# A change to a kernel

A Trainium2 kernel in raw Bass. Each change is traced through the code before it is run; then its result is given, and at the end why.

## The inputs

From the reference program:

~~~python
kernel_name = 'mk_xattn_ffn_d1_seqx_r4_1a51a3'
~~~

The reference program's inputs, by name, type and shape:

~~~text
x: float32 [4, 512, 512]
ctx_2048: float32 [4, 512, 512]
L0_xattn_Wh: float32 [4, 128, 128]
L0_xattn_wg_w: float32 [512, 512]
L0_xattn_wo_w: float32 [512, 512]
L0_xattn_gn_gamma: float32 [512]
L0_xattn_gn_beta: float32 [512]
L0_ffn_Wg: float32 [16, 512]
L0_ffn_W1: float32 [16, 352, 512]
L0_ffn_W3: float32 [16, 352, 512]
L0_ffn_W2: float32 [16, 512, 352]
L0_ffn_Ws1: float32 [704, 512]
L0_ffn_Ws3: float32 [704, 512]
L0_ffn_Ws2: float32 [512, 704]
~~~

## The kernel

This version passes the check below. Parts that the changes do not touch are left out, as marked.

~~~python
from contextlib import ExitStack
import concourse.bass as bass
from concourse import mybir
ALU = mybir.AluOpType
ACT = mybir.ActivationFunctionType
F32 = mybir.dt.float32
F32R = mybir.dt.float32r
BF16 = mybir.dt.bfloat16
I32 = mybir.dt.int32
U32 = mybir.dt.uint32
AX = mybir.AxisListType.X
P = 128
B, S, D = 4, 512, 512
H, HD = 4, 128
KT = D // P
ST = S // P
Q = 32
NQ = P // Q
TOK = B * S
NT = TOK // P
E, G, TOPG, TOPK = 16, 4, 2, 4
EG = E // G
INTER = 352
IC = 3
N_SHARED = 2
XR = 4
XG = 4
GR = 4
NW = E + N_SHARED
W13 = KT * 2 * INTER
WCOL = W13 + IC * D
NR = TOK * TOPK // P + E
NRP = NR + 4
PIECE = 2 * WCOL // NT
LN_EPS, GN_EPS = 1e-5, 1e-3
SENTINEL = -9.0
C_ID, C_UP, C_ONE = 0, 128, 256
C_IOTA, C_CAP, C_LT, C_LG, C_TILE, C_KDEC = 384, 400, 416, 672, 688, 768
C_EPS = 784
C_ALL = 786
HC_W, HC_WT = TOK, TOK + HD
HCOL = TOK + 2 * HD
AT_OFF = [0, 512, 896, 1152]
AT_COL = 1280
def pipeline(eng, tiles, parts, ramp=2, ring=2, each_pass=None):
    most = max(a for a, _ in parts)
    least = min(a for a, _ in parts)
    lo = min(max(0, ramp - least), tiles)
    hi = max(lo, tiles - max(0, most))
    hi -= (hi - lo) % ring
    def peeled(s):
        for ahead, fn in parts:
            t = s + ahead
            if 0 <= t < tiles:
                fn(t, t % ring, t // ring)
    for s in range(-max(0, most), lo):
        peeled(s)
    with eng.Fori(0, (hi - lo) // ring) as j:
        if each_pass:
            each_pass(j)
        for u in range(ring):
            for ahead, fn in parts:
                t = lo + u + ahead
                fn(ring * j + t, t % ring, j + t // ring)
    for s in range(hi, tiles - min(0, least)):
        peeled(s)
def xattn_moe(nc, x, heads, wg, wo, gn, wr, wexp, tables, qdecay, out):
    outer = ExitStack()
    with outer:
        def psum(name, shape, dt):
            return outer.enter_context(nc.psum_tensor(name, shape, dt))
        def sem(name):
            return outer.enter_context(nc.semaphore(name))
        def keep(name, shape, dt):
            return outer.enter_context(nc.sbuf_tensor(name, shape, dt))
# ... lines 76 to 79 left out
        x1 = res[:, :].rearrange("p (t n) -> p t n", t=NT)
        raw = keep("raw", [P, 2, WCOL], F32)
# ... lines 82 to 84 left out
        with ExitStack() as front:
            wg_hi = front.enter_context(nc.sbuf_tensor("wg_hi", [P, KT, D], F32R))
            wg_lo = front.enter_context(nc.sbuf_tensor("wg_lo", [P, KT, D], F32R))
        with ExitStack() as early:
            def sb1(name, shape, dt):
                return early.enter_context(nc.sbuf_tensor(name, shape, dt))
# ... lines 91 to 104 left out
        with ExitStack() as front:
            xn_hi = front.enter_context(nc.sbuf_tensor("xn_hi", [P, 2, KT, P], F32R))
            xn_lo = front.enter_context(nc.sbuf_tensor("xn_lo", [P, 2, KT, P], F32R))
        with ExitStack() as mid:
            def sb2(name, shape, dt):
                return mid.enter_context(nc.sbuf_tensor(name, shape, dt))
# ... lines 111 to 126 left out
        def sb3(name, shape, dt):
            return keep(name, shape, dt)
# ... lines 129 to 132 left out
        hx = sb3("hx", [P, IC * P], F32)
        hhi = sb3("hhi", [P, IC * P], F32R)
        hlo = sb3("hlo", [P, IC * P], F32R)
        ysb = sb3("ysb", [P, 2, D], F32)
        scat = sb3("scat", [P, XR, D], F32)
        gath = raw[:, :, :].rearrange("p a n -> p (a n)")[:, 0:GR * TOPK * D].rearrange("p (r k n) -> p r k n", r=GR, k=TOPK)
        osb = sb3("osb", [P, 2, D], F32)
        rmax = sb3("rmax", [P, 2, NT], F32)
        score = sb3("score", [P, NT, E], F32)
        gsc = sb3("gsc", [P, NT, G], F32)
        gcmp = sb3("gcmp", [P, 2, NT, G * G], F32)
        gkeep = sb3("gkeep", [P, NT, G], F32)
        masked = sb3("masked", [P, NT, E], F32)
        top8 = sb3("top8", [P, NT, 8], F32)
# ... lines 147 to 151 left out
        tcmp = sb3("tcmp", [P, E * E], F32)
        ntile = sb3("ntile", [P, 2, E], F32)
        slot = sb3("slot", [P, NT * E], F32)
        pick = sb3("pick", [P, NT, TOPK * E], F32)
        slotf = sb3("slotf", [P, NT * TOPK], F32)
        sloti = sb3("sloti", [P, NT * TOPK], I32)
        slotc = sb3("slotc", [P, XR, TOPK], I32)
        ecmp = sb3("ecmp", [1, NR, E], F32)
        tabf = sb3("tabf", [1, NRP + E], F32)
        order = sb3("order", [1, NRP + E], I32)
        packf = sb3("packf", [1, NR // XG], F32)
        packed = sb3("packed", [1, NR // XG], I32)
        ps = psum("ps", [P, 8, 512], F32)
        gate_d = nc.dram_tensor("gate_d", [TOK, D], F32, kind="Internal").ap()
        xn_d = nc.dram_tensor("xn_d", [TOK, D], F32, kind="Internal").ap()
        xslot_d = nc.dram_tensor("xslot_d", [NR * P, D], F32, kind="Internal").ap()
        yslot_d = nc.dram_tensor("yslot_d", [NR * P, D], F32, kind="Internal").ap()
# ... lines 169 to 186 left out
        o_normed, o_gamma, o_beta, gated = (sem(n) for n in ("o_normed", "o_gamma", "o_beta", "gated"))
        a_tr, a_xT, a_mm = (sem(n) for n in ("a_tr", "a_xT", "a_mm"))
        x1_ready, l_stats, l_aggr, l_std, l_rstd, xn_ready = (sem(n) for n in ("x1_ready", "l_stats", "l_aggr", "l_std", "l_rstd", "xn_ready"))
        b_tr, b_xT, r_mm, r_ready = (sem(n) for n in ("b_tr", "b_xT", "r_mm", "r_ready"))
        xn_stored = [sem(f"xn_stored{p}") for p in range(2)]
        rt, rt_exp, rt_sel, rt_mm, rt_slots, rt_done = (sem(n) for n in ("rt", "rt_exp", "rt_sel", "rt_mm", "rt_slots", "rt_done"))
        raw_loaded = [sem(f"raw_loaded{p}") for p in range(2)]
        first_hi, first_lo, w_hi = (sem(n) for n in ("first_hi", "first_lo", "w_hi"))
        w13_ready, w2_ready = sem("w13_ready"), sem("w2_ready")
# ... lines 196 to 199 left out
        silu, h_ready, h_tr, h_hi, h_lo, h_pad = (sem(n) for n in ("silu", "h_ready", "h_tr", "h_hi", "h_lo", "h_pad"))
        mm2 = sem("mm2")
        y_out = sem("y_out")
        y_stored = [sem(f"y_stored{p}") for p in range(2)]
        scat_loaded = [sem(f"scat_loaded{r}") for r in range(XR)]
        scattered = [sem(f"scattered{r}") for r in range(XR)]
        slotc_ready = sem("slotc_ready")
        gathered = [sem(f"gathered{r}") for r in range(GR)]
        comb = sem("comb")
        out_stored = [sem(f"out_stored{p}") for p in range(2)]
        block = outer.enter_context(nc.Block())
        def hold(eng, sem, value):
            if type(value) is not int:
                value = eng.snap(eng.to_reg(value))
            eng.wait_ge(c_loaded, 16)
            eng.wait_ge(sem, value)
        def rows(dram, t):
            return dram[bass.ds(t * P, P), :]
        @block.sync
        def _(sp):
            sp.dma_start(xq[:, 0, :], rows(x, 0)).then_inc(x_loaded[0], 16)
            sp.dma_start(const[:, :], tables).then_inc(c_loaded, 16)
            sp.dma_start(xq[:, 1, :], rows(x, 1)).then_inc(x_loaded[1], 16)
            sp.dma_start(wg_sb[:, :, :], wg.rearrange("(k p) n -> p k n", p=P)).then_inc(w1_loaded, 16)
            def load_x(t, r, turn):
                if type(t) is int and t < 2:
                    return
                sp.wait_ge(s1_tr, t + 1)
                sp.dma_start(xq[:, r, :], rows(x, t)).then_inc(x_loaded[r], 16)
            def store_gate(t, r, turn):
                p = r % 2
                sp.wait_ge(s1_gate, 2 + t + 1)
                sp.dma_start(rows(gate_d, t), gate_out[:, p, :]).then_inc(gate_stored[p], 16)
            pipeline(sp, NT, [(3, load_x), (-1, store_gate)], ring=XR)
            sp.dma_start(wo_sb[:, :, :], wo.rearrange("(k p) n -> p k n", p=P)).then_inc(w3_loaded, 16)
            sp.dma_start(gn_sb[:, :, :], gn[None, :, :].to_broadcast([P, 2, D])).then_inc(w3_loaded, 16)
            sp.dma_start(wr_sb[:, :, :], wr.rearrange("(k p) n -> p k n", p=P)).then_inc(w3_loaded, 16)
            sp.wait_ge(zero_ready, 1)
            for c in range(NR // 8):
                sp.dma_start(xslot_d[c * 8 * P:(c + 1) * 8 * P, :].rearrange("(p r) n -> p r n", p=P),
                             zero[:, None, :].to_broadcast([P, 8, D])).then_inc(zeroed, 16)
            for p in range(2):
                sp.wait_ge(gate_stored[p], 16 * (NT // 2))
            def load_gate(t, p, half):
                if type(t) is not int or t >= 2:
                    sp.wait_ge(a_tr, t - 1)
                sp.dma_start(gin[:, p, :], rows(gate_d, t)).then_inc(gate_loaded[p], 16)
            def load_x3(t, p, half):
                if type(t) is not int or t >= 2:
                    sp.wait_ge(x1_ready, t - 1)
                sp.dma_start(xin[:, p, :], rows(x, t)).then_inc(x3_loaded[p], 16)
            def store_xn(t, p, half):
                sp.wait_ge(xn_ready, t + 1)
                sp.dma_start(rows(xn_d, t), xr[:, p, :]).then_inc(xn_stored[p], 16)
            pipeline(sp, NT, [(2, load_gate), (-1, store_xn), (1, load_x3)])
            for p in range(2):
                sp.wait_ge(xn_stored[p], 16 * (NT // 2))
            sp.wait_ge(r_ready, NT)
            def load_tile(base, src):
                def fn(t, r, turn):
                    sp.wait_ge(x_tr, base + t + 1)
                    blocks = rows(src, t).rearrange("(c i) (q n) -> i q c n", i=Q, q=NQ)
                    for q in range(NQ):
                        sp.dma_start(xg[q * Q:(q + 1) * Q, r, :].rearrange("i (c n) -> i c n", c=NQ),
                                     blocks[:, q, :, :]).then_inc(xg_loaded[r], 16)
                return fn
            def store_y(t, r, turn):
                p = r % 2
                sp.wait_ge(y_out, 2 + NT + t + 1)
                sp.dma_start(rows(yslot_d, t), ysb[:, p, :]).then_inc(y_stored[p], 16)
            def store_out(t, r, turn):
                p = r % 2
                sp.wait_ge(y_out, 2 + NT + NR + t + 1)
                sp.dma_start(rows(out, t), osb[:, p, :]).then_inc(out_stored[p], 16)
            pipeline(sp, NT, [(XG, load_tile(0, xn_d))], ring=XG)
            for r in range(XR):
                sp.wait_ge(scattered[r], 16 * TOPK * (NT // XR))
            pipeline(sp, NR, [(XG, load_tile(NT, xslot_d)), (-1, store_y)], ring=XG)
            pipeline(sp, NT, [(XG, load_tile(NT + NR, xn_d)), (-1, store_out)], ring=XG)
            for p in range(2):
                sp.wait_ge(out_stored[p], 16 * (NT // 2))
        @block.gpsimd
        def _(pool):
            def load_head(h):
                if h >= 2:
                    pool.wait_ge(s_mm, ST * (h - 1))
                pool.dma_start(head_in[:, h % 2, :], heads[h, :, :]).then_inc(head_loaded[h % 2], 16)
# ... lines 287 to 289 left out
            for h in range(2):
                pool.wait_ge(s1_tr, XR + 1 + 4 * h)
                load_head(h)
            pool.dma_start(qdec[:, :, :], qdecay[None, :, :].to_broadcast([P, H, S])).then_inc(qdec_loaded, 16)
            pool.wait_ge(s1_tr, XR + NT)
            for p in range(2):
                pool.dma_start(raw[:, p, :], wexp[p, :, :]).then_inc(raw_loaded[p], 16)
            def diagonals(h, p, half):
                for j in range(ST):
                    pool.wait_ge(at_max, ST * h + j + 1)
                    blk = at_sb[:, AT_OFF[j]:AT_OFF[j] + P]
                    pool.affine_select(out=blk, in_=blk, compare_op=ALU.is_ge, fill=0.0, base=0,
                                       pattern=[[1, P]], channel_multiplier=-1).then_inc(at_ready, 1)
# ... lines 303 to 306 left out
            def split(o, p, half, before):
                up, down = slice(0, W13), slice(W13, WCOL)
                hold(pool, raw_loaded[p], 16 * (half + 1))
                hold(pool, mm1, 2 + before)
                pool.tensor_copy(whi[:, p, up], raw[:, p, up]).then_inc(w_hi, 1)
                hold(pool, w_hi, 2 * o - 3)
                pool.tensor_tensor(wlo[:, p, up], raw[:, p, up], whi[:, p, up].bitcast(F32), ALU.subtract).then_inc(w13_ready, 1)
                hold(pool, mm2, before)
                pool.tensor_copy(whi[:, p, down], raw[:, p, down]).then_inc(w_hi, 1)
                hold(pool, w_hi, 2 * o - 2)
                pool.tensor_tensor(wlo[:, p, down], raw[:, p, down], whi[:, p, down].bitcast(F32), ALU.subtract).then_inc(w2_ready, 1)
            def next_raw(o, p):
                hold(pool, w13_ready, o + 1)
                hold(pool, w2_ready, o + 1)
                pool.dma_start(raw[:, p, :], wexp[bass.ds(o + 2, 1), :, :].rearrange("a p n -> p (a n)")).then_inc(raw_loaded[p], 16)
            def affine(t, p, half):
                hold(pool, o_normed, t + 1)
                pool.tensor_tensor(o_sb[:, bass.ds(t, 1), :], o_sb[:, bass.ds(t, 1), :], gn_sb[:, 0:1, :], ALU.mult).then_inc(o_gamma, 1)
                hold(pool, o_gamma, t + 1)
                pool.tensor_tensor(o_sb[:, bass.ds(t, 1), :], o_sb[:, bass.ds(t, 1), :], gn_sb[:, 1:2, :], ALU.add).then_inc(o_beta, 1)
            pool.wait_ge(w3_loaded, 48)
            pipeline(pool, NT, [(0, affine)], ramp=0)
            for o in range(2):
                pool.wait_ge(first_lo, NT)
                pool.dma_start(raw[:, o, :], wexp[o + 2, :, :]).then_inc(raw_loaded[o], 16)
            pool.wait_ge(rt_slots, 1)
            pool.wait_ge(zeroed, 16 * (NR // 8))
            def load_scat(t, r, turn):
                if type(t) is not int or t >= XR:
                    hold(pool, scattered[r], 16 * TOPK * turn)
                pool.dma_start(scat[:, r, :], rows(xn_d, t)).then_inc(scat_loaded[r], 16)
                pool.tensor_copy(slotc[:, r, :], sloti[:, bass.ds(t * TOPK, TOPK)]).then_inc(slotc_ready, 1)
            def scatter(t, r, turn):
                hold(pool, scat_loaded[r], 16 * (turn + 1))
                hold(pool, slotc_ready, t + 1)
                for k in range(TOPK):
                    pool.indirect_dma_start(
                        out=xslot_d, out_offset=bass.IndirectOffsetOnAxis(ap=slotc[:, r, k:k + 1], axis=0),
                        in_=scat[:, r, :], in_offset=None).then_inc(scattered[r], 16)
            pipeline(pool, NT, [(2, load_scat), (0, scatter)], ramp=XR, ring=XR)
            pool.wait_ge(rt_done, 1)
            def tiles_through(o):
                return pool.value_load(order[0:1, bass.ds(o + NRP - 2, 1)], min_val=NT, max_val=NT + NR)
            def set_and_next(o, p, half):
                split(o + 2, p, half + 1, tiles_through(o + 2))
                next_raw(o + 2, p)
            pipeline(pool, NW - 4, [(0, set_and_next)], ramp=0)
            for o in range(NW - 2, NW):
                split(o, o % 2, o // 2, tiles_through(o))
            for p in range(2):
                pool.wait_ge(y_stored[p], 16 * (NR // 2))
            def gather(t, r, turn):
                if type(t) is not int or t >= GR:
                    hold(pool, comb, TOPK * (t - GR + 1))
                pool.tensor_copy(slotc[:, r, :], sloti[:, bass.ds(t * TOPK, TOPK)]).then_inc(slotc_ready, 1)
                hold(pool, slotc_ready, NT + t + 1)
                for k in range(TOPK):
                    pool.indirect_dma_start(
                        out=gath[:, r, k, :], out_offset=None, in_=yslot_d,
                        in_offset=bass.IndirectOffsetOnAxis(ap=slotc[:, r, k:k + 1], axis=0)).then_inc(gathered[r], 16)
            pipeline(pool, NT, [(0, gather)], ramp=GR, ring=GR)
        @block.scalar
        def _(act):
            act.sem_inc(s1_gate, 2)
            act.sem_inc(y_out, 2)
            act.wait_ge(zero_ready, 1)
            act.activation(sd3[:, 0, 0:1], zero[:, 0:1], ACT.Sqrt).then_inc(warm, 1)
            act.wait_ge(c_loaded, 16)
            def wg_split():
                act.wait_ge(w1_loaded, 16)
                for k in range(KT):
                    act.activation(wg_hi[:, k, :], wg_sb[:, k, :], ACT.Copy).then_inc(wg_high, 1)
            def std_1(t, p, half):
                act.wait_ge(s1_aggr, t + 1)
                act.activation(sd1[:, p, 0:1], mv1[:, p, 1:2], ACT.Sqrt, bias=const[:, C_EPS:C_EPS + 1]).then_inc(s1_std, 1)
            def evac_1(t, p, half):
                act.wait_ge(s1_tr, XR + t + 1)
                act.wait_ge(s1_mm, t + 1)
                act.activation(xn_hi[:, p, :, :], ps[:, p, :], ACT.Copy).then_inc(s1_xT, 1)
            def keep_1(t, p, half):
                act.wait_ge(s1_xlo, t + 1)
                act.activation(xnT[:, :, bass.ds(t * P, P)], ps[:, p, :].rearrange("p (k n) -> p k n", k=KT), ACT.Copy).then_inc(s1_xnT, 1)
            def relu_1(t, p, half):
                act.wait_ge(s1_mm, 2 + t + 1)
                if type(t) is not int or t >= 2:
                    act.wait_ge(gate_stored[p], 16 * half)
                act.activation(gate_out[:, p, :], ps[:, 2 + p, :], ACT.Relu).then_inc(s1_gate, 1)
            def wg_first(t, p, half):
                if type(t) is int and t == 1:
                    wg_split()
# ... lines 397 to 418 left out
            def first_high(t, p, half):
                act.activation(whi_all[:, bass.ds(t * PIECE, PIECE)], raw_all[:, bass.ds(t * PIECE, PIECE)], ACT.Copy).then_inc(first_hi, 1)
            def evac_a(t, p, half):
                act.wait_ge(a_tr, t + 1)
                if type(t) is not int or t >= 2:
                    act.wait_ge(a_mm, t - 1)
                act.activation(xT[:, p, :, :], ps[:, p, :], ACT.Copy).then_inc(a_xT, 1)
            def evac_b(t, p, half):
                act.wait_ge(b_tr, t + 1)
                if type(t) is not int or t >= 2:
                    act.wait_ge(r_mm, t - 1)
                act.activation(xT2[:, p, :, :], ps[:, 4 + p, :], ACT.Copy).then_inc(b_xT, 1)
            def std_3(t, p, half):
                act.wait_ge(l_aggr, t + 1)
                act.activation(sd1[:, p, 0:1], mv1[:, p, 1:2], ACT.Sqrt, bias=const[:, C_EPS:C_EPS + 1]).then_inc(l_std, 1)
# ... lines 434 to 436 left out
            def silu_g(base):
                def fn(t, p, half):
                    act.wait_ge(mm1, 2 + base + t + 1)
                    act.wait_ge(h_ready, base + t)
                    act.activation(sg[:, :], ps[:, 2, 0:INTER], ACT.Silu).then_inc(silu, 1)
                return fn
            def x_high(base):
                def fn(t, p, half):
                    act.wait_ge(x_tr, XG + base + t + 1)
                    act.wait_ge(mm1, base + t + 1)
                    act.activation(xhi[:, p, :], ps[:, p, :], ACT.Copy).then_inc(x_hi, 1)
                return fn
            def h_high(base):
                def fn(t, p, half):
                    act.wait_ge(h_tr, base + t + 1)
                    act.wait_ge(mm2, base + t)
                    act.activation(hhi[:, :], ps[:, 4, 0:IC * P], ACT.Copy).then_inc(h_hi, 1)
                return fn
            def y_evac(t, p, half):
                act.wait_ge(mm2, NT + t + 1)
                if type(t) is not int or t >= 2:
                    act.wait_ge(y_stored[p], 16 * half)
                act.activation(ysb[:, p, :], ps[:, 5 + p, :], ACT.Copy).then_inc(y_out, 1)
            pipeline(act, NT, [(1, x_high(0)), (0, silu_g(0)), (0, h_high(0))])
            pipeline(act, NR, [(1, x_high(NT)), (0, silu_g(NT)), (-1, y_evac), (0, h_high(NT))])
            pipeline(act, NT, [(1, x_high(NT + NR)), (0, silu_g(NT + NR)), (0, h_high(NT + NR))])
        @block.tensor
        def _(pe):
            pe.sem_inc(s1_tr, XR)
            pe.sem_inc(s1_mm, 2)
            pe.sem_inc(mm1, 2)
            pe.wait_ge(c_loaded, 16)
            def transposes(dst, src, n, done):
                for k in range(n):
                    mm = pe.transpose(dst[:, k * P:(k + 1) * P], src[:, k * P:(k + 1) * P], ident)
                mm.then_inc(done, 1)
            def tr_1(t, r, turn):
                p = r % 2
                pe.wait_ge(s1_xn, t + 1)
                if type(t) is not int or t >= 2:
                    pe.wait_ge(s1_xlo, t - 1)
                    pe.wait_ge(s1_xnT, t - 1)
                transposes(ps[:, p, :], xq[:, r, :], KT, s1_tr)
            def gate_1(t, r, turn):
                p = r % 2
                pe.wait_ge(s1_xlo, t + 1)
# ... lines 483 to 535 left out
            def tr_a(t, p, half):
                pe.wait_ge(gated, t + 1)
                if type(t) is not int or t >= 2:
                    pe.wait_ge(a_xT, t - 1)
                transposes(ps[:, p, :], gin[:, p, :], KT, a_tr)
            def proj(t, p, half):
                pe.wait_ge(a_xT, t + 1)
                if type(t) is not int or t >= 2:
                    pe.wait_ge(x1_ready, t - 1)
                for k in range(KT):
                    mm = pe.matmul(ps[:, 2 + p, :], xT[:, p, k, :], wo_sb[:, k, :], start=(k == 0), stop=(k == KT - 1))
                mm.then_inc(a_mm, 1)
            def tr_b(t, p, half):
                pe.wait_ge(xn_ready, t + 1)
                if type(t) is not int or t >= 2:
                    pe.wait_ge(b_xT, t - 1)
                transposes(ps[:, 4 + p, :], xr[:, p, :], KT, b_tr)
            def router(t, p, half):
                pe.wait_ge(b_xT, t + 1)
                if type(t) is not int or t >= 2:
                    pe.wait_ge(r_ready, t - 1)
                for k in range(KT):
                    mm = pe.matmul(ps[:, 6 + p, 0:E], xT2[:, p, k, :], wr_sb[:, k, :], start=(k == 0), stop=(k == KT - 1))
                mm.then_inc(r_mm, 1)
            pipeline(pe, NT, [(1, tr_a), (0, proj), (-1, tr_b), (-2, router)])
            def route(t, r, turn):
                if type(t) is not int or t != 1:
                    return
                pe.wait_ge(rt_sel, 1)
                pe.wait_ge(cbf_ready, 1)
                pe.matmul(ps[:, 7, 0:NT * E], cbf[:, 0, :], sel[:, :], start=True, stop=False, skip_group_check=True)
                for d in range(1, NT):
                    pe.matmul(ps[:, 7, d * E:NT * E], cbf[:, 1, :], sel[:, 0:(NT - d) * E], start=False, stop=(d == NT - 1), skip_group_check=True)
                for i in range(NT):
                    mm = pe.matmul(ps[:, 7, NT * E:(NT + 1) * E], cbf[:, 1, :], sel[:, i * E:(i + 1) * E], start=(i == 0), stop=(i == NT - 1))
                mm.then_inc(rt_mm, 1)
            def up(base, which):
                def fn(t, r, turn):
                    p = r % 2
                    a, need = which(t, 2 + r)
                    pe.wait_ge(x_lo, base + t + 1)
                    pe.wait_ge(h_ready, base + t)
                    pe.wait_ge(w13_ready, need)
                    for m in range(2):
                        for k in range(KT):
                            c = (2 * k + m) * INTER
                            xh, xl = xhi[:, p, k * P:(k + 1) * P], xlo[:, p, k * P:(k + 1) * P]
                            wh, wl = whi[:, a, c:c + INTER], wlo[:, a, c:c + INTER]
                            pe.matmul(ps[:, 2 + m, 0:INTER], xh, wh, start=(k == 0), stop=False)
                            pe.matmul(ps[:, 2 + m, 0:INTER], xh, wl, start=False, stop=False)
                            mm = pe.matmul(ps[:, 2 + m, 0:INTER], xl, wh, start=False, stop=(k == KT - 1))
                    mm.then_inc(mm1, 1)
                return fn
            def down(base, which):
                def fn(t, r, turn):
                    p = r % 2
                    a, need = which(t, (r + 2) % XG)
                    pe.wait_ge(h_lo, base + t + 1)
                    pe.wait_ge(w2_ready, need)
                    pe.wait_ge(y_out, base + t + 1)
                    for k in range(IC):
                        c = W13 + k * D
                        hh, hl = hhi[:, k * P:(k + 1) * P], hlo[:, k * P:(k + 1) * P]
                        wh, wl = whi[:, a, c:c + D], wlo[:, a, c:c + D]
                        pe.matmul(ps[:, 5 + p, :], hh, wh, start=(k == 0), stop=False)
                        pe.matmul(ps[:, 5 + p, :], hh, wl, start=False, stop=False)
                        mm = pe.matmul(ps[:, 5 + p, :], hl, wh, start=False, stop=(k == IC - 1))
                    mm.then_inc(mm2, 1)
                return fn
            def tr_h(base):
                def fn(t, p, half):
                    pe.wait_ge(h_ready, base + t + 1)
                    pe.wait_ge(h_lo, base + t)
                    transposes(ps[:, 4, :], hx[:, :], IC, h_tr)
                return fn
            words = []
            def load_words(j):
                words[:] = [pe.value_load(packed[0:1, bass.ds(j + i, 1)], min_val=0, max_val=32 ** XG - 1) for i in range(2)]
            def routed(t, entry):
                if type(t) is int:
                    need = pe.value_load(order[0:1, t:t + 1], min_val=2, max_val=E + 1)
                else:
                    need = words[entry // XG] // 32 ** (entry % XG) % 32
                return bass.ds((need + 1) % 2, 1), need
            def phase(base, tiles, which, each_pass=None):
                extra = [(0, route)] if base == 0 else []
                pipeline(pe, tiles, extra + [(-1, down(base, which)), (0, tr_h(base)), (1, up(base, which))],
                         ring=XG, each_pass=each_pass)
            pe.wait_ge(h_pad, 1)
            pe.wait_ge(r_ready, NT)
            phase(0, NT, lambda t, place: (0, 1))
            pe.wait_ge(rt_done, 1)
            phase(NT, NR, routed, load_words)
            phase(NT + NR, NT, lambda t, place: (1, NW))
        @block.vector
        def _(dve):
            def norm_1(t, r, turn):
                p = r % 2
                hold(dve, x_loaded[r], 16 * (turn + 1))
                dve.bn_stats(st1[:, p, :], xq[:, r, :]).then_inc(s1_stats, 1)
                hold(dve, s1_stats, t + 1)
                dve.bn_aggr(mv1[:, p, :], st1[:, p, :]).then_inc(s1_aggr, 1)
                dve.wait_ge(s1_std, t + 1)
                dve.reciprocal(sd1[:, p, 1:2], sd1[:, p, 0:1]).then_inc(s1_rstd, 1)
                dve.wait_ge(s1_rstd, t + 1)
                dve.tensor_scalar(xq[:, r, :], xq[:, r, :], mv1[:, p, 0:1], sd1[:, p, 1:2], ALU.subtract, ALU.mult).then_inc(s1_xn, 1)
            def low_1(t, r, turn):
                p = r % 2
                dve.wait_ge(s1_xT, t + 1)
                if type(t) is not int or t >= 2:
                    dve.wait_ge(s1_mm, t + 1)
                dve.tensor_tensor(xn_lo[:, p, :, :], ps[:, p, :].rearrange("p (k n) -> p k n", k=KT),
                                  xn_hi[:, p, :, :].bitcast(F32), ALU.subtract).then_inc(s1_xlo, 1)
            def wg_rest(t, r, turn):
                if type(t) is int and t == 1:
                    for k in range(KT):
                        dve.wait_ge(wg_high, k + 1)
                        dve.tensor_tensor(wg_lo[:, k, :], wg_sb[:, k, :], wg_hi[:, k, :].bitcast(F32), ALU.subtract).then_inc(wg_low, 1)
# ... lines 654 to 695 left out
            def first_low(t, p, half):
                dve.wait_ge(first_hi, t + 1)
                at = bass.ds(t * PIECE, PIECE)
                dve.tensor_tensor(wlo_all[:, at], raw_all[:, at], whi_all[:, at].bitcast(F32), ALU.subtract).then_inc(first_lo, 1)
            def norm_o(t, p, half):
                dve.tensor_scalar(o_sb[:, bass.ds(t, 1), :], o_sb[:, bass.ds(t, 1), :], mv3[:, bass.ds(t, 1), 0],
                                  sd3[:, 1, bass.ds(t, 1)], ALU.subtract, ALU.mult).then_inc(o_normed, 1)
            def gate_o(t, p, half):
                dve.wait_ge(o_beta, t + 1)
                dve.wait_ge(gate_loaded[p], 16 * (half + 1))
                dve.tensor_tensor(gin[:, p:p + 1, :], gin[:, p:p + 1, :], o_sb[:, bass.ds(t, 1), :], ALU.mult).then_inc(gated, 1)
# ... lines 707 to 722 left out
            def keep_logits(t, p, half):
                dve.wait_ge(r_mm, t + 1)
                dve.tensor_copy(logits[:, bass.ds(t, 1), :], ps[:, 6 + p:7 + p, 0:E]).then_inc(r_ready, 1)
# ... lines 726 to 730 left out
            def step(ins):
                steps[0] += 1
                ins.then_inc(rt, 1)
                dve.wait_ge(rt, steps[0])
# ... lines 735 to 740 left out
            def h_mult(base):
                def fn(t, p, half):
                    dve.wait_ge(silu, base + t + 1)
                    dve.wait_ge(h_tr, base + t)
                    dve.tensor_tensor(hx[:, 0:INTER], ps[:, 3, 0:INTER], sg[:, :], ALU.mult).then_inc(h_ready, 1)
                return fn
            def x_turn(base):
                def fn(t, r, turn):
                    p = r % 2
                    dve.wait_ge(xg_loaded[r], 16 * NQ * (base // XG + turn + 1))
                    if base or type(t) is not int or t >= 2:
                        dve.wait_ge(x_lo, base + t - 1)
                    dve.transpose(ps[:, p, :], xg[:, r, :].rearrange("p (c k j) -> p k c j", c=NQ, k=KT)).then_inc(x_tr, 1)
                return fn
            def x_low(base):
                def fn(t, r, turn):
                    p = r % 2
                    dve.wait_ge(x_hi, base + t + 1)
                    dve.tensor_tensor(xlo[:, p, :], ps[:, p, :], xhi[:, p, :].bitcast(F32), ALU.subtract).then_inc(x_lo, 1)
                return fn
            def h_low(base):
                def fn(t, p, half):
                    dve.wait_ge(h_hi, base + t + 1)
                    dve.tensor_tensor(hlo[:, :], ps[:, 4, 0:IC * P], hhi[:, :].bitcast(F32), ALU.subtract).then_inc(h_lo, 1)
                return fn
            def add_shared(base):
              def fn(t, r, turn):
                p = r % 2
                dve.wait_ge(mm2, base + t + 1)
                dve.tensor_tensor(x1[:, bass.ds(t, 1), :], x1[:, bass.ds(t, 1), :], ps[:, 5 + p:6 + p, :], ALU.add).then_inc(y_out, 1)
              return fn
# ... lines 772 to 777 left out
            def r_scores():
                dve.wait_ge(rt_exp, 1)
                step(dve.tensor_reduce(rmax[:, 0, :], score[:, :, :], AX, ALU.add))
                step(dve.reciprocal(rmax[:, 1, :], rmax[:, 0, :]))
                step(dve.tensor_tensor(score[:, :, :], score[:, :, :], rmax[:, 1, :, None].to_broadcast([P, NT, E]), ALU.mult))
                step(dve.tensor_reduce(gsc[:, :, :], score[:, :, :].rearrange("p t (g e) -> p (t g) e", g=G), AX, ALU.max))
                step(dve.tensor_tensor(beats.rearrange("p t (g o) -> p t g o", g=G), other, mine, ALU.is_gt))
                step(dve.tensor_tensor(ties.rearrange("p t (g o) -> p t g o", g=G), other, mine, ALU.is_equal))
            def r_groups():
                step(dve.tensor_tensor(ties, ties, const[:, None, C_LG:C_LG + G * G].to_broadcast([P, NT, G * G]), ALU.mult))
                step(dve.tensor_tensor(beats, beats, ties, ALU.add))
                step(dve.tensor_reduce(gkeep[:, :, :], beats.rearrange("p t (g o) -> p (t g) o", g=G), AX, ALU.add))
                step(dve.tensor_scalar(gkeep[:, :, :], gkeep[:, :, :], TOPG - 0.5, -2.0, ALU.is_gt, ALU.mult))
                step(dve.tensor_tensor(masked[:, :, :].rearrange("p t (g e) -> p (t g) e", g=G),
                                       score[:, :, :].rearrange("p t (g e) -> p (t g) e", g=G),
                                       gkeep[:, :, :].rearrange("p t g -> p (t g)")[:, :, None].to_broadcast([P, NT * G, EG]), ALU.add))
                for t in range(NT):
                    last = dve.max(top8[:, t, :], masked[:, t, :])
                step(last)
            def r_experts():
                for t in range(NT):
                    last = dve.max_index(top8i[:, t, :], top8[:, t, :], masked[:, t, :])
                step(last)
                step(dve.tensor_copy(top8f[:, :, :], top8i[:, :, :]))
                step(dve.tensor_tensor(hot, top8f[:, :, 0:TOPK, None].to_broadcast([P, NT, TOPK, E]),
                                       const[:, None, None, C_IOTA:C_IOTA + E].to_broadcast([P, NT, TOPK, E]), ALU.is_equal))
                step(dve.tensor_reduce(self32[:, :, :], onehot[:, :, :].rearrange("p t (k e) -> p t e k", k=TOPK), AX, ALU.add))
                dve.tensor_copy(sel[:, :], self32[:, :, :].rearrange("p t e -> p (t e)")).then_inc(rt_sel, 1)
            def r_places():
# ... lines 807 to 814 left out
                step(dve.scalar_tensor_tensor(slot[:, :].rearrange("p (t e) -> p t e", t=NT), ntile[:, 1, None, :].to_broadcast([P, NT, E]),
                                              float(P), ps[:, 7, 0:NT * E].rearrange("p (t e) -> p t e", t=NT), ALU.mult, ALU.add))
            def r_slots():
                step(dve.tensor_tensor(pick[:, :, :].rearrange("p t (k e) -> p t k e", k=TOPK), hot,
                                       slot[:, :].rearrange("p (t e) -> p t e", t=NT)[:, :, None, :].to_broadcast([P, NT, TOPK, E]), ALU.mult))
                step(dve.tensor_reduce(slotf[:, :], pick[:, :, :].rearrange("p t (k e) -> p (t k) e", k=TOPK), AX, ALU.add))
                dve.tensor_copy(sloti[:, :], slotf[:, :]).then_inc(rt_slots, 1)
            def r_tables():
                step(dve.tensor_tensor(ntile[0:1, 0, :], ntile[0:1, 0, :], ntile[0:1, 1, :], ALU.add))
                step(dve.tensor_tensor(ecmp[:, :, :], ntile[0:1, 0, None, :].to_broadcast([1, NR, E]),
# ... lines 825 to 831 left out
                entry = [tabf[:, i:i + XG * (n - 1) + 1:XG] for i in range(2, 2 + XG)]
                step(dve.scalar_tensor_tensor(packf[:, :], entry[3], 32.0, entry[2], ALU.mult, ALU.add))
                step(dve.scalar_tensor_tensor(packf[:, :], packf[:, :], 32.0, entry[1], ALU.mult, ALU.add))
                step(dve.scalar_tensor_tensor(packf[:, :], packf[:, :], 32.0, entry[0], ALU.mult, ALU.add))
                dve.tensor_copy(packed[:, :], packf[:, :]).then_inc(rt_done, 1)
            def route(t, r, turn):
                if type(t) is int and t < 3:
                    for part in ((r_experts,), (r_places, r_slots), (r_tables,))[t]:
                        part()
            def combine(t, r, turn):
                dve.wait_ge(gathered[r], 16 * TOPK * (turn + 1))
                for k in range(TOPK):
                    if k:
                        dve.wait_ge(comb, TOPK * t + k)
                    dve.scalar_tensor_tensor(x1[:, bass.ds(t, 1), :], gath[:, r, k:k + 1, :], top8[:, bass.ds(t, 1), k],
                                             x1[:, bass.ds(t, 1), :], ALU.mult, ALU.add).then_inc(comb, 1)
            def finish(t, r, turn):
                p = r % 2
                dve.wait_ge(mm2, NT + NR + t + 1)
                dve.wait_ge(comb, TOPK * (t + 1))
                if type(t) is not int or t >= 2:
                    dve.wait_ge(out_stored[p], 16 * (GR // 2 * turn + r // 2))
                dve.tensor_tensor(osb[:, p:p + 1, :], x1[:, bass.ds(t, 1), :], ps[:, 5 + p:6 + p, :], ALU.add).then_inc(y_out, 1)
            r_scores()
            r_groups()
            pipeline(dve, NT, [(2, x_turn(0)), (1, x_low(0)), (0, h_mult(0)), (-1, add_shared(0)), (0, h_low(0)), (0, route)], ring=XG)
            pipeline(dve, NR, [(2, x_turn(NT)), (1, x_low(NT)), (0, h_mult(NT)), (0, h_low(NT))], ring=XG)
            pipeline(dve, NT, [(2, x_turn(NT + NR)), (1, x_low(NT + NR)), (0, h_mult(NT + NR)), (0, h_low(NT + NR)), (-1, combine), (-1, finish)], ring=GR)
def constants():
    import numpy as np
    c = np.zeros((P, C_ALL), np.float32)
    r = np.arange(P)
    c[:, C_ID:C_ID + P] = np.eye(P)
    c[:, C_UP:C_UP + P] = r[:, None] < r[None, :]
    c[:, C_ONE:C_ONE + P] = 1.0
    e = np.arange(E)
    c[:, C_IOTA:C_IOTA + E] = e
    c[:, C_CAP:C_CAP + E] = P * e
    c[:, C_LT:C_LT + E * E] = (e[None, :] < e[:, None]).reshape(-1)
    g = np.arange(G)
    c[:, C_LG:C_LG + G * G] = (g[None, :] < g[:, None]).reshape(-1)
    c[:, C_TILE:C_TILE + NR] = np.arange(NR)
    c[:, C_EPS] = LN_EPS
    c[:, C_EPS + 1] = GN_EPS
    gam = 1.0 - 2.0 ** (-5.0 - np.arange(H, dtype=np.float64))
    query = gam[:, None] ** -np.arange(S, dtype=np.float64)[None, :]
    key = 1.0 / query / np.sqrt(np.cumsum(query, axis=1)) / np.sqrt(float(HD))
    c[:, C_KDEC:C_KDEC + H * ST] = key.reshape(H * ST, P).T
    return c, query.astype(np.float32)
def kernel(**inputs):
# ... lines 882 to 889 left out
    def pieces(w1, w3, w2):
        def blocked(w):
            return w.T.reshape(NQ, KT, Q, INTER).transpose(1, 0, 2, 3).reshape(KT, P, INTER)
        up = np.stack([blocked(w1), blocked(w3)], axis=2)
        down = np.zeros((IC * P, D), w2.dtype)
        down[:INTER] = w2.T
        return np.concatenate([up.transpose(1, 0, 2, 3).reshape(P, W13),
                               down.reshape(IC, P, D).transpose(1, 0, 2).reshape(P, IC * D)], axis=1)
# ... lines 898 to 908 left out
    aps = [nc.dram_tensor(n, a.shape, mybir.dt.from_np(a.dtype), kind="ExternalInput").ap() for n, a in arrays.items()]
    out = nc.dram_tensor("y_out", (B, S, D), F32, kind="ExternalOutput").ap()
# ... lines 911 to 914 left out
~~~

## The check

Each version is built for the chip and then run in the instruction-level simulator with its race detector on. The run must end, and the outputs must be finite and agree with the reference within bounds. A version can fail by a data race, a semaphore race, a deadlock, NaN or inf, wrong values, a read of memory that it has not written, or a refusal by the build. The simulator fills memory that was never written with NaN and refuses most reads of bytes that still belong to an earlier tile.

## Change 1, to the kernel above

~~~diff
--- before.py
+++ after.py
@@ -34,6 +34,7 @@
 PIECE = 2 * WCOL // NT
 LN_EPS, GN_EPS = 1e-5, 1e-3
 SENTINEL = -9.0
+LAG, PACE = 3, 5
 C_ID, C_UP, C_ONE = 0, 128, 256
 C_IOTA, C_CAP, C_LT, C_LG, C_TILE, C_KDEC = 384, 400, 416, 672, 688, 768
 C_EPS = 784
@@ -64,6 +65,36 @@
                 fn(ring * j + t, t % ring, j + t // ring)
     for s in range(hi, tiles - min(0, least)):
         peeled(s)
+def stream(eng, phases, aheads, ring, ramp=2):
+    most, least = max(aheads), min(aheads)
+    starts = [sum(ph[0] for ph in phases[:i]) for i in range(len(phases) + 1)]
+    def peeled(s):
+        for i, ahead in enumerate(aheads):
+            for p, (tiles, looped, fns, each_pass) in enumerate(phases):
+                t = s + ahead - starts[p]
+                if 0 <= t < tiles and fns[i]:
+                    fns[i](t, t % ring, t // ring)
+    at = -max(0, most)
+    for p, (tiles, looped, fns, each_pass) in enumerate(phases):
+        lo = starts[p] + min(max(0, ramp - least), tiles)
+        hi = max(lo, starts[p] + tiles - max(0, most))
+        hi = hi - (hi - lo) % ring if looped else lo
+        while at < lo:
+            peeled(at)
+            at += 1
+        if hi > lo:
+            with eng.Fori(0, (hi - lo) // ring) as j:
+                if each_pass:
+                    each_pass(j)
+                for u in range(ring):
+                    for i, ahead in enumerate(aheads):
+                        t = lo - starts[p] + u + ahead
+                        if fns[i]:
+                            fns[i](ring * j + t, t % ring, j + t // ring)
+            at = hi
+    while at < starts[-1] - min(0, least):
+        peeled(at)
+        at += 1
 def xattn_moe(nc, x, heads, wg, wo, gn, wr, wexp, tables, qdecay, out):
     outer = ExitStack()
     with outer:
@@ -136,7 +167,6 @@
         ysb = sb3("ysb", [P, 2, D], F32)
         scat = sb3("scat", [P, XR, D], F32)
         gath = raw[:, :, :].rearrange("p a n -> p (a n)")[:, 0:GR * TOPK * D].rearrange("p (r k n) -> p r k n", r=GR, k=TOPK)
-        osb = sb3("osb", [P, 2, D], F32)
         rmax = sb3("rmax", [P, 2, NT], F32)
         score = sb3("score", [P, NT, E], F32)
         gsc = sb3("gsc", [P, NT, G], F32)
@@ -155,7 +185,6 @@
         pick = sb3("pick", [P, NT, TOPK * E], F32)
         slotf = sb3("slotf", [P, NT * TOPK], F32)
         sloti = sb3("sloti", [P, NT * TOPK], I32)
-        slotc = sb3("slotc", [P, XR, TOPK], I32)
         ecmp = sb3("ecmp", [1, NR, E], F32)
         tabf = sb3("tabf", [1, NRP + E], F32)
         order = sb3("order", [1, NRP + E], I32)
@@ -203,7 +232,6 @@
         y_stored = [sem(f"y_stored{p}") for p in range(2)]
         scat_loaded = [sem(f"scat_loaded{r}") for r in range(XR)]
         scattered = [sem(f"scattered{r}") for r in range(XR)]
-        slotc_ready = sem("slotc_ready")
         gathered = [sem(f"gathered{r}") for r in range(GR)]
         comb = sem("comb")
         out_stored = [sem(f"out_stored{p}") for p in range(2)]
@@ -251,10 +279,6 @@
             def store_xn(t, p, half):
                 sp.wait_ge(xn_ready, t + 1)
                 sp.dma_start(rows(xn_d, t), xr[:, p, :]).then_inc(xn_stored[p], 16)
-            pipeline(sp, NT, [(2, load_gate), (-1, store_xn), (1, load_x3)])
-            for p in range(2):
-                sp.wait_ge(xn_stored[p], 16 * (NT // 2))
-            sp.wait_ge(r_ready, NT)
             def load_tile(base, src):
                 def fn(t, r, turn):
                     sp.wait_ge(x_tr, base + t + 1)
@@ -263,19 +287,36 @@
                         sp.dma_start(xg[q * Q:(q + 1) * Q, r, :].rearrange("i (c n) -> i c n", c=NQ),
                                      blocks[:, q, :, :]).then_inc(xg_loaded[r], 16)
                 return fn
+            def first_tiles(t, p, half):
+                if type(t) is int and t == NT - 2:
+                    sp.wait_ge(gated, XG)
+                    for r in range(XG):
+                        sp.wait_ge(xn_stored[r % 2], 16 * (r // 2 + 1))
+                        load_tile(0, xn_d)(r, r, 0)
+            pipeline(sp, NT, [(2, load_gate), (-1, store_xn), (1, load_x3), (0, first_tiles)])
+            for p in range(2):
+                sp.wait_ge(xn_stored[p], 16 * (NT // 2))
+            sp.wait_ge(r_ready, NT)
+            def next_tile(t, r, turn):
+                if type(t) is not int or t >= XG:
+                    load_tile(0, xn_d)(t, r, turn)
             def store_y(t, r, turn):
                 p = r % 2
                 sp.wait_ge(y_out, 2 + NT + t + 1)
                 sp.dma_start(rows(yslot_d, t), ysb[:, p, :]).then_inc(y_stored[p], 16)
             def store_out(t, r, turn):
-                p = r % 2
                 sp.wait_ge(y_out, 2 + NT + NR + t + 1)
-                sp.dma_start(rows(out, t), osb[:, p, :]).then_inc(out_stored[p], 16)
-            pipeline(sp, NT, [(XG, load_tile(0, xn_d))], ring=XG)
+                sp.wait_ge(comb, TOPK * (t + 1))
+                sp.dma_start(rows(out, t), x1[:, t, :]).then_inc(out_stored[r % 2], 16)
+            def load_scat(t, r, turn):
+                if type(t) is not int or t >= XR:
+                    sp.wait_ge(scattered[r], 16 * TOPK * turn)
+                sp.dma_start(scat[:, r, :], rows(xn_d, t)).then_inc(scat_loaded[r], 16)
+            pipeline(sp, NT, [(XG, next_tile), (-2, load_scat)], ring=XG)
             for r in range(XR):
                 sp.wait_ge(scattered[r], 16 * TOPK * (NT // XR))
-            pipeline(sp, NR, [(XG, load_tile(NT, xslot_d)), (-1, store_y)], ring=XG)
-            pipeline(sp, NT, [(XG, load_tile(NT + NR, xn_d)), (-1, store_out)], ring=XG)
+            stream(sp, [(NR, True, (load_tile(NT, xslot_d), store_y, None), None),
+                        (NT, False, (load_tile(NT + NR, xn_d), None, store_out), None)], (XG, -1, -3), XG)
             for p in range(2):
                 sp.wait_ge(out_stored[p], 16 * (NT // 2))
         @block.gpsimd
@@ -331,19 +372,12 @@
                 pool.dma_start(raw[:, o, :], wexp[o + 2, :, :]).then_inc(raw_loaded[o], 16)
             pool.wait_ge(rt_slots, 1)
             pool.wait_ge(zeroed, 16 * (NR // 8))
-            def load_scat(t, r, turn):
-                if type(t) is not int or t >= XR:
-                    hold(pool, scattered[r], 16 * TOPK * turn)
-                pool.dma_start(scat[:, r, :], rows(xn_d, t)).then_inc(scat_loaded[r], 16)
-                pool.tensor_copy(slotc[:, r, :], sloti[:, bass.ds(t * TOPK, TOPK)]).then_inc(slotc_ready, 1)
-            def scatter(t, r, turn):
-                hold(pool, scat_loaded[r], 16 * (turn + 1))
-                hold(pool, slotc_ready, t + 1)
+            for t in range(NT):
+                pool.wait_ge(scat_loaded[t % XR], 16 * (t // XR + 1))
                 for k in range(TOPK):
                     pool.indirect_dma_start(
-                        out=xslot_d, out_offset=bass.IndirectOffsetOnAxis(ap=slotc[:, r, k:k + 1], axis=0),
-                        in_=scat[:, r, :], in_offset=None).then_inc(scattered[r], 16)
-            pipeline(pool, NT, [(2, load_scat), (0, scatter)], ramp=XR, ring=XR)
+                        out=xslot_d, out_offset=bass.IndirectOffsetOnAxis(ap=sloti[:, t * TOPK + k:t * TOPK + k + 1], axis=0),
+                        in_=scat[:, t % XR, :], in_offset=None).then_inc(scattered[t % XR], 16)
             pool.wait_ge(rt_done, 1)
             def tiles_through(o):
                 return pool.value_load(order[0:1, bass.ds(o + NRP - 2, 1)], min_val=NT, max_val=NT + NR)
@@ -355,16 +389,14 @@
                 split(o, o % 2, o // 2, tiles_through(o))
             for p in range(2):
                 pool.wait_ge(y_stored[p], 16 * (NR // 2))
-            def gather(t, r, turn):
-                if type(t) is not int or t >= GR:
-                    hold(pool, comb, TOPK * (t - GR + 1))
-                pool.tensor_copy(slotc[:, r, :], sloti[:, bass.ds(t * TOPK, TOPK)]).then_inc(slotc_ready, 1)
-                hold(pool, slotc_ready, NT + t + 1)
+            pool.wait_ge(w2_ready, NW)
+            for t in range(NT):
+                if t >= GR:
+                    pool.wait_ge(comb, TOPK * (t - GR + 1))
                 for k in range(TOPK):
                     pool.indirect_dma_start(
-                        out=gath[:, r, k, :], out_offset=None, in_=yslot_d,
-                        in_offset=bass.IndirectOffsetOnAxis(ap=slotc[:, r, k:k + 1], axis=0)).then_inc(gathered[r], 16)
-            pipeline(pool, NT, [(0, gather)], ramp=GR, ring=GR)
+                        out=gath[:, t % GR, k, :], out_offset=None, in_=yslot_d,
+                        in_offset=bass.IndirectOffsetOnAxis(ap=sloti[:, t * TOPK + k:t * TOPK + k + 1], axis=0)).then_inc(gathered[t % GR], 16)
         @block.scalar
         def _(act):
             act.sem_inc(s1_gate, 2)
@@ -458,8 +490,8 @@
                     act.wait_ge(y_stored[p], 16 * half)
                 act.activation(ysb[:, p, :], ps[:, 5 + p, :], ACT.Copy).then_inc(y_out, 1)
             pipeline(act, NT, [(1, x_high(0)), (0, silu_g(0)), (0, h_high(0))])
-            pipeline(act, NR, [(1, x_high(NT)), (0, silu_g(NT)), (-1, y_evac), (0, h_high(NT))])
-            pipeline(act, NT, [(1, x_high(NT + NR)), (0, silu_g(NT + NR)), (0, h_high(NT + NR))])
+            stream(act, [(NR, True, (x_high(NT), silu_g(NT), y_evac, h_high(NT)), None),
+                         (NT, True, (x_high(NT + NR), silu_g(NT + NR), None, h_high(NT + NR)), None)], (1, 0, -1, 0), 2)
         @block.tensor
         def _(pe):
             pe.sem_inc(s1_tr, XR)
@@ -617,16 +649,12 @@
                 else:
                     need = words[entry // XG] // 32 ** (entry % XG) % 32
                 return bass.ds((need + 1) % 2, 1), need
-            def phase(base, tiles, which, each_pass=None):
-                extra = [(0, route)] if base == 0 else []
-                pipeline(pe, tiles, extra + [(-1, down(base, which)), (0, tr_h(base)), (1, up(base, which))],
-                         ring=XG, each_pass=each_pass)
             pe.wait_ge(h_pad, 1)
-            pe.wait_ge(r_ready, NT)
-            phase(0, NT, lambda t, place: (0, 1))
+            first, last = (lambda t, place: (0, 1)), (lambda t, place: (1, NW))
+            pipeline(pe, NT, [(0, route), (-1, down(0, first)), (0, tr_h(0)), (1, up(0, first))], ring=XG)
             pe.wait_ge(rt_done, 1)
-            phase(NT, NR, routed, load_words)
-            phase(NT + NR, NT, lambda t, place: (1, NW))
+            stream(pe, [(NR, True, (down(NT, routed), tr_h(NT), up(NT, routed)), load_words),
+                        (NT, True, (down(NT + NR, last), tr_h(NT + NR), up(NT + NR, last)), None)], (-1, 0, 1), XG)
         @block.vector
         def _(dve):
             def norm_1(t, r, turn):
@@ -835,28 +863,35 @@
                 step(dve.scalar_tensor_tensor(packf[:, :], packf[:, :], 32.0, entry[0], ALU.mult, ALU.add))
                 dve.tensor_copy(packed[:, :], packf[:, :]).then_inc(rt_done, 1)
             def route(t, r, turn):
-                if type(t) is int and t < 3:
-                    for part in ((r_experts,), (r_places, r_slots), (r_tables,))[t]:
+                if type(t) is int and t < 4:
+                    for part in ((r_scores, r_groups), (r_experts,), (r_places, r_slots), (r_tables,))[t]:
                         part()
-            def combine(t, r, turn):
-                dve.wait_ge(gathered[r], 16 * TOPK * (turn + 1))
-                for k in range(TOPK):
-                    if k:
-                        dve.wait_ge(comb, TOPK * t + k)
-                    dve.scalar_tensor_tensor(x1[:, bass.ds(t, 1), :], gath[:, r, k:k + 1, :], top8[:, bass.ds(t, 1), k],
-                                             x1[:, bass.ds(t, 1), :], ALU.mult, ALU.add).then_inc(comb, 1)
-            def finish(t, r, turn):
+            issued = {"comb": 0, "y_out": 2 + NT + NR}
+            def add_last(t, r, turn):
                 p = r % 2
                 dve.wait_ge(mm2, NT + NR + t + 1)
-                dve.wait_ge(comb, TOPK * (t + 1))
-                if type(t) is not int or t >= 2:
-                    dve.wait_ge(out_stored[p], 16 * (GR // 2 * turn + r // 2))
-                dve.tensor_tensor(osb[:, p:p + 1, :], x1[:, bass.ds(t, 1), :], ps[:, 5 + p:6 + p, :], ALU.add).then_inc(y_out, 1)
-            r_scores()
-            r_groups()
-            pipeline(dve, NT, [(2, x_turn(0)), (1, x_low(0)), (0, h_mult(0)), (-1, add_shared(0)), (0, h_low(0)), (0, route)], ring=XG)
-            pipeline(dve, NR, [(2, x_turn(NT)), (1, x_low(NT)), (0, h_mult(NT)), (0, h_low(NT))], ring=XG)
-            pipeline(dve, NT, [(2, x_turn(NT + NR)), (1, x_low(NT + NR)), (0, h_mult(NT + NR)), (0, h_low(NT + NR)), (-1, combine), (-1, finish)], ring=GR)
+                if issued["comb"]:
+                    dve.wait_ge(comb, issued["comb"])
+                dve.tensor_tensor(x1[:, t:t + 1, :], x1[:, t:t + 1, :], ps[:, 5 + p:6 + p, :], ALU.add).then_inc(y_out, 1)
+                issued["y_out"] += 1
+            def combine(quarter):
+                def fn(s, r, turn):
+                    begin, end = (max(0, min(TOPK * NT, ((4 * u + v) - 4 * LAG) * PACE // 4)) for u, v in ((s, quarter), (s, quarter + 1)))
+                    for n in range(begin, end):
+                        t, k = n // TOPK, n % TOPK
+                        if k == 0:
+                            dve.wait_ge(gathered[t % GR], 16 * TOPK * (t // GR + 1))
+                        dve.wait_ge(y_out, issued["y_out"])
+                        if n:
+                            dve.wait_ge(comb, n)
+                        dve.scalar_tensor_tensor(x1[:, t:t + 1, :], gath[:, t % GR, k:k + 1, :], top8[:, t:t + 1, k],
+                                                 x1[:, t:t + 1, :], ALU.mult, ALU.add).then_inc(comb, 1)
+                        issued["comb"] += 1
+                return fn
+            pipeline(dve, NT, [(2, x_turn(0)), (1, x_low(0)), (0, h_mult(0)), (-1, add_shared(0)), (0, h_low(0)), (1, route)], ring=XG)
+            stream(dve, [(NR, True, (x_turn(NT), None, x_low(NT), None, h_mult(NT), None, None, h_low(NT), None), None),
+                         (NT, False, (x_turn(NT + NR), combine(0), x_low(NT + NR), combine(1), h_mult(NT + NR), add_last, combine(2),
+                                      h_low(NT + NR), combine(3)), None)], (2, 0, 1, 0, 0, -1, 0, 0, 0), XG)
 def constants():
     import numpy as np
     c = np.zeros((P, C_ALL), np.float32)
~~~

### Trace

1. The diff, in order.
 - `LAG, PACE = 3, 5` and a new `stream()`, which joins phases without draining between them.
 - `osb`, `slotc` and `slotc_ready` are removed, so later `sb3` buffers move down.
 - sync: `first_tiles` loads `xg[0..3]` early; `next_tile` skips t<4; `load_scat` moves here; `store_out` reads `x1`; one stream covers NR+NT.
 - gpsimd: unrolled scatter and gather take offsets from `sloti`; new `wait_ge(w2_ready, NW)`.
 - scalar and tensor: last two phases streamed; `pe.wait_ge(r_ready, NT)` removed.
 - vector: `r_scores` and `r_groups` move into `route`; `combine` is split into quarters; `add_last` adds into `x1`.

2. `first_tiles` and the parameters. NT=16, NR=80. The sync pipeline has aheads 2,-1,1,0, so lo=3, hi=14 less 11%2, that is 13. Step s=14 is peeled and `t == NT - 2` is met with an int, once. Before it, `load_gate(15)` (s=13) and `load_x3(15)` (s=14) are issued. A stall here holds back only xn stores 14 and 15; xr slot 1 needs only store 13, already issued. No cycle.

3. Can `wait_ge(xn_stored[r % 2], 16 * (r // 2 + 1))` be met by later stores? Reuse of `xr[:, p]` has to wait for its store; that line sits in `norm_x1`, left out. With it, each store of a parity follows the completion of the preceding one, and at s=14 `xn_ready` is 14, so tiles 0..3 landed long before.

4. What does `xg` overlay? The allocations are left out. The wait `gated >= XG` fits `xg` (4*2048 = 8192 bytes) lying over `o_sb` tiles 0..3, whose last reader is `gate_o`. If `xg`, `xhi`, `xlo`, `sg`, `hx`, `hhi`, `hlo` come in that order, they end near 22 KB, inside the 32 KB of a float `o_sb`. This cannot be confirmed. `rmax` and `score` move by 4096 bytes; ACT writes `score` after logits, and whether it now lies over `xr` while store 15 runs is not printed. This stays open.

5. Removed `r_ready` wait on PE. Banks 2 and 3 are first written by `up(0)`, behind `x_lo >= 1`. That increment is on DVE after every `keep_logits`, on a strict FIFO. Bank 4 comes behind `h_ready`, banks 5/6 behind `h_lo`, bank 7 behind `rt_sel`. `x_turn(0)` writes banks 0/1 after every `keep_logits` has waited for `r_mm`, which PE raises behind `proj` and its wait `a_xT` for ACT's `evac_a`, the reader there. Ordered.

6. `route` with ahead 1: DVE peels s=-2..2, so `route(0..3)` runs at s=-1,0,1,2. Experts, places and tables stay at s=0,1,2. PE's `route(1)` at s=1 waits `rt_sel` from the end of DVE s=0, whose `h_low(0)` needs only PE s=0. No cycle. After the loop hi is 11, so later int t are 12 and up, ignored.

7. `load_scat` on sync, possibly over logits. `load_scat(0)` is at s=2, after `next_tile(6)` waits `x_tr >= 7`, counting the initial XG that `x_high` implies. That is `x_turn(2)`, at DVE s=0, after `r_scores` waited `rt_exp`. So the exp has read its input. `load_scat(4)` at s=6 waits `scattered[0] >= 64`; gpsimd needs `rt_slots` from DVE s=1, whose tile 3 is loaded. `load_scat` in the loop starts at t=2 with turn j+0, a wait for 0. All progress.

8. Scatter offsets: `sloti` is complete at `rt_slots`, and nothing rewrites it. Each offset is `[P,1]` I32. The Pool copy and its ordering semaphore go together. `gath` covers `raw`; `w2_ready >= 18` is the last of 2+16 increments, and `split(17)` had waited `w_hi >= 32` before its last subtract. Ring reuse keeps `comb >= 4(t-3)`.

9. `stream` on PE: lo=3, hi=79 (76%4=0), the same as before, so `load_words(j)` still matches `entry`. At s=79 PE does `down(78)`, `tr_h(79)`, then `up` of the last phase, waiting `w13_ready >= 18`. Can gpsimd need `down(79)`, at s=80, for that? `split(16)` holds `mm2` at the tiles through weight 14, `split(17)` holds `mm1` at those through 15. With about 512 rows per expert the last expert and the padding take several tiles, leaving the values below 96. `r_tables` is partly left out, but the `E+1` cap on `need` fits padding going to the last expert. No cycle at such a draw.

10. `stream` on DVE: lo=3, hi=75; the second phase is peeled to s=96, so `add_last(15)` runs. Aheads (2,0,1,0,0,-1,0,0,0) line up with the nine functions. On ACT lo=3, hi=79, then 83..94 looped; `y_evac(79)` is in peeled s=80. On sync lo=5, hi=73, then peeled to s=98, reaching `store_out(15)`.

11. Does `add_last(0)` raise `y_out` before `y_evac(79)`, letting `store_y(79)` (`>= 98`) pass wrongly? `down` of last tile 0 waits only `y_out >= 97`. But it also waits `h_lo >= 97`, hence `h_hi >= 97`, and ACT issues that `h_high` after `y_evac(79)` at s=80. The Trainium skill (TensorE page) calls ACT strict FIFO. The ACT increment precedes; the order closes.

12. `combine`: at t=3 the quarters give n 0..1, 1..2, 2..3, 3..5; at t=15 the end is 65 clipped to 64. Every n is covered once. Each waits `comb >= n` and `y_out >= issued`; `add_last` waits the issued `comb`. So all x1 updates are serial, even across tiles. `add_last(0)` and `(1)` precede any combine and need no comb.

13. `store_out(t)` at s=83+t needs 4(t+1) combines; DVE issues 5(t+1) by its step t+3, which needs tile t+5, while sync has loaded t+7. It waits both `y_out >= 98+t+1` and `comb`, so `x1[:, t, :]` is final. `y_out` beyond 98 comes from DVE alone. `out_stored` is waited only in total, 128 each.

14. Weighing. The riskiest order, `y_out` across ACT and DVE, is closed by `h_high` behind `y_evac`. What stays open is SBUF placement after removing `osb`, and the early `xg` load guarded by `gated >= XG`; a fault there would be a data race. No printed line shows one. A pass is expected.

Verdict before the run: it passes the check (chance of passing: 77 in 100).

### Result

The version passed the check. It also gave the right result on a Trainium2 chip.

## Why change 1 passed

A near version failed with a data race:

~~~text
RaceCondition: Single-core race (core 0)
WRITE(raw) without proper synchronization with prior op READ(raw) which is Pool instruction #214, but this WRITE is only synchronized with Pool instructions through #213. The current op is SDMA packets on SWDGE queue 0 (qPoolDynamic) engines 0,1,2,3,4,5,6,7,8,9,10,11,12,13,14,15 (#101 on engine 0).
Prior Instruction I-1392 :  PL TensorTensor wait:S[w_hi]>=32 out=[dt.float32r@wlo_set+7168:[[8704, 128], [1, 1536]]] in=[dt.float32@raw_set+7168:[[8704, 128], [1, 1536]], dt.float32@whi_set+7168:[[8704, 128], [1, 1536]]] op=AluOpType.subtract  update:S[w2_ready]++1
[cut]
~~~

From that version to this one:

~~~diff
--- before.py
+++ after.py
@@ -35,5 +35,5 @@
 LN_EPS, GN_EPS = 1e-5, 1e-3
 SENTINEL = -9.0
-LAG, PACE, SOON = 3, 5, 10
+LAG, PACE = 3, 5
 C_ID, C_UP, C_ONE = 0, 128, 256
 C_IOTA, C_CAP, C_LT, C_LG, C_TILE, C_KDEC = 384, 400, 416, 672, 688, 768
@@ -390,4 +390,5 @@
             for p in range(2):
                 pool.wait_ge(y_stored[p], 16 * (NR // 2))
+            pool.wait_ge(w2_ready, NW)
             for t in range(NT):
                 if t >= GR:
@@ -866,12 +867,12 @@
                     for part in ((r_scores, r_groups), (r_experts,), (r_places, r_slots), (r_tables,))[t]:
                         part()
+            issued = {"comb": 0, "y_out": 2 + NT + NR}
             def add_last(t, r, turn):
                 p = r % 2
                 dve.wait_ge(mm2, NT + NR + t + 1)
-                if t < SOON:
-                    dve.wait_ge(comb, TOPK * max(0, t - 2))
-                else:
-                    dve.wait_ge(comb, TOPK * (t + 1))
+                if issued["comb"]:
+                    dve.wait_ge(comb, issued["comb"])
                 dve.tensor_tensor(x1[:, t:t + 1, :], x1[:, t:t + 1, :], ps[:, 5 + p:6 + p, :], ALU.add).then_inc(y_out, 1)
+                issued["y_out"] += 1
             def combine(quarter):
                 def fn(s, r, turn):
@@ -881,10 +882,10 @@
                         if k == 0:
                             dve.wait_ge(gathered[t % GR], 16 * TOPK * (t // GR + 1))
-                            if t < SOON:
-                                dve.wait_ge(y_out, 2 + NT + NR + t + 1)
+                        dve.wait_ge(y_out, issued["y_out"])
                         if n:
                             dve.wait_ge(comb, n)
                         dve.scalar_tensor_tensor(x1[:, t:t + 1, :], gath[:, t % GR, k:k + 1, :], top8[:, t:t + 1, k],
                                                  x1[:, t:t + 1, :], ALU.mult, ALU.add).then_inc(comb, 1)
+                        issued["comb"] += 1
                 return fn
             pipeline(dve, NT, [(2, x_turn(0)), (1, x_low(0)), (0, h_mult(0)), (-1, add_shared(0)), (0, h_low(0)), (1, route)], ring=XG)
~~~

The riskiest place is the reuse of `raw`. `gath` is a view of its first 8192 of 8704 elements per partition, while the last `split(17)` subtract reads elements 7168 to 8703. The overlap, 7168 to 8191, is slots k=2 and k=3 of `gath` row 3, so the racing write is likely a gather for t=3, the first use of that row.

The near version lacks `pool.wait_ge(w2_ready, NW)`. Its message names the TensorTensor waiting `S[w_hi]>=32`, which is `2 * o - 2` at o=17, and says the write is ordered only through Pool #213. That Pool issued the DMA later does not order its write after the read. The `y_stored` waits do not help: routed tiles need `w2_ready` of at most `E + 1`, 17, and only the last phase needs 18.

In the starting kernel the `slotc` copy and its `hold(pool, slotc_ready, NT + t + 1)` sat between subtract and gather, so a later Pool completion covered the read. This change deletes both; the `NW` wait, 18, replaces them by waiting on the subtract's own increment.

The rule comes from the message, and the Trainium skill's DMA and GPSIMD pages agree: an ordering is had from a completion semaphore. The near version on a chip: not run.

The trace in hindsight. The forecast was right. Step 8 decided it: `w2_ready >= 18` is the last of 2+16 increments, with `w_hi >= 32` before that subtract, the very instruction in the message. It did not say that the removed `slotc_ready` wait had given this order. Step 14 ranked the `y_out` order above this one.

Steps 3 and 5 lean on `norm_x1`, left out; step 4 guesses the overlay of `xg`; step 9 guesses from `r_tables` where padding goes. For the tested input, the pass settles step 4's placement doubt as far as the race detector sees, and that step 9's cycle did not occur.

To carry over. When a change deletes a small copy and its wait on the queue that issues a DMA, check whether that wait also ordered the DMA's write after an earlier compute read of the reused buffer, and which semaphore now covers that read.
